# A change to a kernel

A Trainium2 kernel in raw Bass. Each change is traced through the code before it is run; then its result is given, and at the end why.

## The inputs

From the reference program:

~~~python
kernel_name = 'mk_gnn_preln_d2_gnn_r8_997d68'
~~~

The reference program's inputs, by name, type and shape:

~~~text
x: float32 [6250, 128]
src: int32 [100000]
dst: int32 [100000]
edge_attr_128: float32 [100000, 128]
L0_gnn_W1: float32 [2, 128, 128]
L0_gnn_b1: float32 [2, 128]
L0_gnn_gamma: float32 [2, 128]
L0_gnn_beta: float32 [2, 128]
L0_gnn_W2: float32 [2, 128, 128]
L0_gnn_b2: float32 [2, 128]
L1_gnn_w1a: float32 [128, 128]
L1_gnn_b1a: float32 [128]
L1_gnn_w1b: float32 [128, 128]
L1_gnn_b1b: float32 [128]
L1_gnn_eps1: float32 []
L1_gnn_w2a: float32 [128, 128]
L1_gnn_b2a: float32 [128]
L1_gnn_w2b: float32 [128, 128]
L1_gnn_b2b: float32 [128]
L1_gnn_eps2: float32 []
~~~

## The kernel

This version passes the check below. Parts that the changes do not touch are left out, as marked.

~~~python
from contextlib import ExitStack
from itertools import accumulate, groupby
from math import sqrt
import concourse.bass as bass
from concourse import mybir
ALU = mybir.AluOpType
ACT = mybir.ActivationFunctionType
AX_X = mybir.AxisListType.X
F32 = mybir.dt.float32
I32 = mybir.dt.int32
I16 = mybir.dt.int16
F16 = mybir.dt.float16
BF16 = mybir.dt.bfloat16
P = 128
NODES = 6250
EDGES = 100000
D = 128
EPP = 4
SUP = P * EPP
SUPERS = -(-EDGES // SUP)
TAIL_START = EDGES - SUP
OVERLAP = SUPERS * SUP - EDGES
SLOTS = 4
# ... lines 24 to 28 left out
BLOCKS = -(-NODES // P)
PADDED = BLOCKS * P
ACC = PADDED + WIN
GB = 4
GROUPS = -(-BLOCKS // GB)
# ... lines 34 to 38 left out
CHUNKS = COUNTED * EPP
# ... lines 40 to 68 left out
RING = 3
# ... lines 70 to 72 left out
RAW_CHUNKS = SLOTS * EPP
# ... lines 74 to 77 left out
    layer, k = divmod(n, TURNS)
# ... lines 79 to 89 left out
SPLIT = [(0, 13), (13, 25), (25, 37), (37, BLOCKS)]
HALF_B = SPLIT[1][1]
PARTS = 3
LN_EPS = 1e-5
BN_EPS = 1e-5
LAYERS = 4
assert SUPERS % SLOTS == 0 and OVERLAP % EPP == 0 and SECOND <= P
assert FIRST <= COUNTED < SUPERS and UNITS == KEPT and KEPT_TURNS % 2 == 1 and SKIP % 2 == 0
assert CB % 2 == 0 and IOTA <= 1024 and MOST_CHUNKS <= CELL_RING and EPP * D == 512
assert CBANKS == 4 and UPG * CW <= 512 and HALF_B * UPG >= CELL_RING * BLOCKS // 2
def group_blocks(g):
    return range(g * GB, min((g + 1) * GB, BLOCKS))
def group_cols(g):
    return g * GB * P, len(group_blocks(g)) * P
# ... lines 104 to 106 left out
def gnn_kernel(nc, x, src, dst, edge_attr, W1, b1, gamma, beta, W2, b2,
               w1a, b1a, w1b, b1b, eps1, w2a, b2a, w2b, b2b, eps2, out):
    with ExitStack() as ctx:
        ctx.enter_context(nc.allow_non_contiguous_dma(reason="columns of biases"))
        def sb(name, shape, dt=F32):
            return ctx.enter_context(nc.sbuf_tensor(name, shape, dt))
        def sem(name):
            return ctx.enter_context(nc.semaphore(name))
        count_store = nc.dram_tensor("count_store", [KEPT, P, CB], F16, kind="Internal").ap()
        table = nc.dram_tensor("node_table", [PADDED, D], F32, kind="Internal").ap()
        ident = sb("ident", [P, P])
        iota_c = sb("iota_c", [P, IOTA], I16)
        round_off = sb("round_off", [P, BLOCKS])
        ones_row = sb("ones_row", [1, P])
        w_first = sb("w_first", [P, LAYERS, D])
        w_second = sb("w_second", [P, LAYERS, D])
# ... lines 123 to 126 left out
        bias_last = sb("bias_last", [P, D])
# ... lines 128 to 130 left out
        hid = sb("hid", [P, PADDED])
        raw = hid[:, 0:4 * SUP].bitcast(I32).rearrange("p (t e) -> p t e", t=4)
        flt = hid[:, 4 * SUP:8 * SUP].rearrange("p (t e) -> p t e", t=4)
        src_c = hid[:, 8 * SUP:8 * SUP + CHUNKS].bitcast(I32).rearrange("p (s j) -> p s j", j=EPP)
        src_hi = hid[:, 8 * SUP + CHUNKS:8 * SUP + 2 * CHUNKS].bitcast(I32).rearrange("p (s j) -> p s j", j=EPP)
        cell_shift_f = hid[0:1, 8 * SUP + 2 * CHUNKS:8 * SUP + 3 * CHUNKS]
        RAW0 = 8 * SUP + 3 * CHUNKS + SUPERS
        raw_stats = hid[:, RAW0:RAW0 + 6 * RAW_CHUNKS].rearrange("p (c k) -> p c k", k=6)
        raw_tmp = hid[:, RAW0 + 6 * RAW_CHUNKS:RAW0 + 9 * RAW_CHUNKS].rearrange("p (k c) -> p k c", k=3)
# ... lines 140 to 145 stand in the diff
        loc_all = sb("loc_all", [P, SUPERS, EPP])
        base_f = hid[0:1, 8 * SUP + 3 * CHUNKS:8 * SUP + 3 * CHUNKS + SUPERS]
        pair_f = sb("pair_f", [1, PAIRED])
        spare = hid[0:1, 0:4 * SUP]
        unit_f = spare[:, 0:3 * KEPT].rearrange("o (k s) -> o k s", k=3)
# ... lines 151 to 154 left out
        reached_f = spare[:, PAIRED:PAIRED + BLOCKS]
# ... lines 156 to 161 left out
        rows_x = sb("rows_x", [P, BLOCKS, D])
        rows_h = sb("rows_h", [P, BLOCKS, D])
        acc = sb("acc", [P, ACC])
        hid_rows = hid[:, :].rearrange("p (b d) -> p b d", d=D)
        ln_tmp = sb("ln_tmp", [P, 3, BLOCKS])
        ln_neg_mean = sb("ln_neg_mean", [P, BLOCKS])
        ln_var = sb("ln_var", [P, BLOCKS])
        ln_rstd = sb("ln_rstd", [P, BLOCKS])
        bn_stats = sb("bn_stats", [P, GROUPS, 6])
# ... lines 171 to 176 left out
        xg = sb("xg", [P, 2, SLOTS, EPP, D])
        first_i = sb("first_i", [1, 2, WINDOWS], I32)
        hot = hid[:, 0:2 * SLOTS * EPP * WIN].rearrange("p (q u j w) -> p q u j w", q=2, u=SLOTS, j=EPP)
        late_hot = rows_h[:, :, :].rearrange("p b d -> p (b d)")[:, 0:2 * SLOTS * EPP * WIN].rearrange(
            "p (q c w) -> p q c w", q=2, w=WIN)
        cell_room = sb("cell_room", [P, max(UPG * HALF_B * CW, CELL_RING * CB)], F16)
        cells = cell_room[:, 0:CELL_RING * CB].rearrange("p (r c) -> p r c", c=CB)
        counts = [cell_room[:, 0:UPG * HALF_B * CW].rearrange("p (s c) -> p s c", s=UPG),
                  hid[:, :].bitcast(F16)[:, 0:UPG * (BLOCKS - HALF_B) * CW].rearrange("p (s c) -> p s c", s=UPG)]
        product = sb("product", [P, UPG, CW])
        count_out = sb("count_out", [P, 2, CB], F16)
# ... lines 188 to 193 stand in the diff
        RING0 = LN0 + 5 * D
        ea = xp_room[:, RING0:RING0 + 2 * RING * SLOTS * EPP * D].bitcast(F32).rearrange(
            "p (t u j d) -> p t u j d", t=RING, u=SLOTS, j=EPP)
        psG = ctx.enter_context(nc.psum_tensor("psG", [P, 4, 512], F32))
        psA = ctx.enter_context(nc.psum_tensor("psA", [P, 4, 512], F32))
        iota_bank = psG[:, 2, :].bitcast(I16)
        ea_stage = psG[:, 3, 0:EPP * D]
        params_loaded = sem("params_loaded")
        x_loaded = [sem(f"x_loaded{g}") for g in range(GROUPS)]
# ... lines 203 to 232 left out
        bias_added = sem("bias_added")
        rows_ready = sem("rows_ready")
        table_written = sem("table_written")
        cols_turned = sem("cols_turned")
        cols_ready = sem("cols_ready")
        first_done = sem("first_done")
        hid_ready = sem("hid_ready")
        bn_var_ready = sem("bn_var_ready")
        bn_std_ready = sem("bn_std_ready")
# ... lines 242 to 247 stand in the diff
        resid_ready = sem("resid_ready")
        hi_ready = sem("hi_ready")
        rest_ready = sem("rest_ready")
        mid_ready = sem("mid_ready")
# ... lines 252 to 262 left out
        ea_loaded = [sem(f"ea_loaded{t}") for t in range(RING)]
# ... lines 264 to 280 left out
        reduced = [sem(f"reduced{q}") for q in range(2)]
        added = sem("added")
        counts_used = [sem(f"counts_used{h}") for h in range(2)]
        products_out = sem("products_out")
# ... lines 285 to 291 stand in the diff
        CHUNK_ROWS = ((0, FIRST), (1, COUNTED - FIRST))
        STAT_COLS = ((0, 0, 0, 3, 2, 0), (1, 0, 3, 1, 0, 256), (2, 1, 0, 1, 1, 256), (3, 1, 1, 3, 3, 0))
        CHUNK_COLS = (((0, 0), (3, 400)), ((2, 0), (3, 432)))
        def load_rounds(eng):
            eng.wait_ge(rounds_ready, 1)
            return eng.value_load(plan_i[0:1, 0:1], min_val=1, max_val=BLOCKS)
# ... lines 298 to 312 left out
        def _(sp):
            def load_indices(arr, k, loaded):
                half = FIRST * SUP
                sp.dma_start(raw[:, k, :], arr[0:half].rearrange("(s e) -> s e", e=SUP)).then_inc(loaded, 16)
                sp.dma_start(raw[0:SECOND - 1, k + 1, :],
                             arr[half:half + (SECOND - 1) * SUP].rearrange("(s e) -> s e", e=SUP)).then_inc(loaded, 16)
                sp.dma_start(raw[SECOND - 1:SECOND, k + 1, :],
                             arr[TAIL_START:EDGES].rearrange("(s e) -> s e", s=1)).then_inc(loaded, 16)
            load_indices(src, 0, src_loaded)
            sp.wait_ge(pad_cleared, 1)
            for g in range(GROUPS):
                b0, nb = g * GB, len(group_blocks(g))
                if g < GROUPS - 1:
                    sp.dma_start(rows_x[:, b0:b0 + nb, :],
                                 x[b0 * P:(b0 + nb) * P, :].rearrange("(b p) d -> p b d", p=P)).then_inc(x_loaded[g], 16)
                else:
                    sp.dma_start(rows_x[0:LAST_BLOCK, b0, :], x[b0 * P:NODES, :]).then_inc(x_loaded[g], 16)
            load_indices(dst, 2, dst_loaded)
            for l in range(2):
                sp.dma_start(w_first[:, l, :], W1[l]).then_inc(params_loaded, 16)
                sp.dma_start(w_second[:, l, :], W2[l]).then_inc(params_loaded, 16)
                for dst_col, a in ((bias_first[:, l:l + 1], b1), (bias_second[:, l:l + 1], b2),
                                   (bn_gamma[:, l:l + 1], gamma), (bn_beta[:, l:l + 1], beta)):
                    sp.dma_start(dst_col, a[l:l + 1, :].rearrange("o d -> d o")).then_inc(params_loaded, 16)
            for k, a in enumerate((w1a, w1b, w2a, w2b)):
                sp.dma_start(w_rows[:, k, :], a).then_inc(params_loaded, 16)
# ... lines 339 to 344 stand in the diff
            def load_turn(n):
                k, t = n % TURNS, n % RING
                e0 = k * SLOTS * SUP
                most = SLOTS - 1
                sp.dma_start(ea[:, t, 0:most, :, :].rearrange("p u j d -> p u (j d)"),
# ... lines 350 to 352 left out
                sp.dma_start(ea[:, t, most, :, :].rearrange("p j d -> p (j d)"),
                             edge_attr[e1:e1 + SUP, :].rearrange("(p j) d -> p (j d)", j=EPP)
                             ).then_inc(ea_loaded[t], 16)
            def store_table(version):
                for g in range(GROUPS):
                    b0, nb = g * GB, len(group_blocks(g))
                    sp.wait_ge(rows_ready, version * LG + g + 1)
                    sp.dma_start(table_b[:, b0:b0 + nb, :], rows_h[:, b0:b0 + nb, :]).then_inc(table_written, 16)
            def edges(layer):
                for n in range(layer * TURNS, (layer + 1) * TURNS):
                    for k in units_in(turn_chunks(n)):
                        sp.wait_ge(count_evicted, k + 1)
                        sp.dma_start(count_store[k], count_out[:, k % 2, :]).then_inc(count_stored[k % 2], 16)
                    if n + RING < EDGE_TURNS:
                        sp.wait_ge(scattered[n % 2], sp.snap(rounds * (n // 2 + 1) + 1))
                        load_turn(n + RING)
            def load_half(layer, k, h):
                group = 0 if isinstance(k, int) else sp.snap(k * use).with_bounds(min_val=0, max_val=LEFT_PAIRS)
                n = sp.snap(k + groups_before(layer, pairs) + 1)
                b = (slice(0, HALF_B * CW), slice(HALF_B * CW, CB))[h]
                sp.wait_ge(counts_used[h], n)
                sp.dma_start(counts[h][:, :, :],
                             count_store[bass.DynSlice(group * UPG, UPG), :, b].rearrange("s p c -> p s c")
                             ).then_inc(counts_loaded[h], 16)
            def load_counts(layer):
                sp.wait_ge(parts_ready, (layer - 1) * NSPLIT)
                load_half(layer, 0, 1)
                with sp.Fori(0, pairs) as k:
# ... lines 381 to 384 left out
            for n in range(1, RING):
                load_turn(n)
            rounds = load_rounds(sp)
# ... lines 388 to 390 left out
            skipped, pairs, use = load_plan(sp)
            sp.wait_ge(cells_used, CHUNKS)
            for h in range(2):
                sp.wait_ge(count_stored[h], 16 * len(range(h, UNITS, 2)))
# ... lines 395 to 400 left out
            for g in range(GROUPS):
                b0, nb = g * GB, len(group_blocks(g))
                sp.wait_ge(rows_ready, LAYERS * LG + g + 1)
                if g < GROUPS - 1:
                    sp.dma_start(out[b0 * P:(b0 + nb) * P, :].rearrange("(b p) d -> p b d", p=P),
                                 rows_h[:, b0:b0 + nb, :]).then_inc(out_written, 16)
                else:
                    sp.dma_start(out[b0 * P:NODES, :], rows_h[0:LAST_BLOCK, b0, :]).then_inc(out_written, 16)
            sp.wait_ge(out_written, 16 * GROUPS)
        @block.gpsimd
        def _(pool):
            nc.gpsimd.memset(rows_x[:, BLOCKS - 1, :], 0.0).then_inc(pad_cleared, 1)
            nc.gpsimd.memset(acc[:, PADDED:ACC], 0.0).then_inc(consts_made, 1)
            nc.gpsimd.memset(small_eps[:, :], LN_EPS).then_inc(consts_made, 1)
            nc.gpsimd.memset(ident[:, :], 0.0).then_inc(consts_made, 1)
# ... lines 416 to 423 left out
            for layer in range(2):
                if layer == 1:
                    pool.wait_ge(table_written, 16 * GROUPS * 2)
                for n in range(layer * TURNS, (layer + 1) * TURNS):
                    if n == RAW_TURNS:
                        pool.wait_ge(table_written, 16 * GROUPS)
# ... lines 430 to 441 left out
            for layer in range(2, LAYERS):
                pool.wait_ge(table_written, 16 * GROUPS * (layer + 1))
# ... lines 444 to 459 left out
        def _(act):
# ... lines 461 to 466 left out
            def norm_rows(q, version):
                act.wait_ge(ln_var_ready, q + 1)
                act.activation(ln_rstd[:, :], ln_var[:, :], ACT.Sqrt, bias=small_eps[:, 0:1]).then_inc(ln_std_ready, 1)
                if version > 0:
                    act.wait_ge(table_written, 16 * LG * version)
# ... lines 472 to 490 left out
            def stage_attributes(i):
                n, u = divmod(i, SLOTS)
                if u == 0:
                    act.wait_ge(ea_loaded[n % RING], 32 * (n // RING + 1))
                act.copy(ea_stage, ea[:, n % RING, u, :, :].rearrange("p j d -> p (j d)")).then_inc(ea_staged, 1)
# ... lines 496 to 525 left out
            def counted_edges(layer):
# ... lines 527 to 532 left out
                def product_out(k, adds):
# ... lines 534 to 536 left out
                    act.copy(product[:, :, :], psA[:, 0, 0:UPG * CW].rearrange("p (s c) -> p s c", s=UPG)
# ... lines 538 to 544 left out
            def split_features(layer):
                for c in range(NSPLIT + 1):
                    if c < NSPLIT:
                        a, b = SPLIT[c]
                        act.wait_ge(rows_ready, (layer + 1) * LG)
                        act.activation(xp[:, a:b, 0, :], rows_h[:, a:b, :], ACT.Copy,
# ... lines 551 to 555 left out
            def hidden(layer, g):
                c0, w = group_cols(g)
                act.wait_ge(first_done, layer * LG + g + 1)
                bank = g % 4 if layer != 2 else g % 2
                act.activation(hid[:, c0:c0 + w], psG[:, bank, 0:w], ACT.Identity if layer < 2 else ACT.Relu,
                               bias=bias_first[:, layer:layer + 1]).then_inc(hid_ready, 1)
            def second_out(layer, g):
                c0, w = group_cols(g)
                act.wait_ge(second_done, layer * LG + g + 1)
                act.activation(acc[:, c0:c0 + w], psA[:, g % 4, 0:w], ACT.Relu,
                               bias=bias_second[:, layer:layer + 1]).then_inc(next_ready, 1)
# ... lines 567 to 575 stand in the diff
                if layer < 2:
                    for g in range(GROUPS):
                        hidden(layer, g)
                    act.wait_ge(bn_var_ready, layer + 1)
# ... lines 580 to 586 stand in the diff
                        act.activation(hid[:, c0:c0 + w], hid[:, c0:c0 + w], ACT.Relu, bias=bn_shift[:, 0:1],
                                       scale=bn_scale[:, 0:1]).then_inc(act_ready, 1)
# ... lines 589 to 595 stand in the diff
                c0, w = group_cols(g)
                act.wait_ge(cols_turned, g + 1)
                act.copy(acc[:, c0:c0 + w], psG[:, g % 4, 0:w]).then_inc(cols_ready, 1)
            centre_raw(0)
            act.wait_ge(weights_turned, 1)
            for k in range(4):
                dst_w = (w_first, w_second)[k % 2]
                act.copy(dst_w[:, 2 + k // 2, :], psG[:, 1, k * P:(k + 1) * P]).then_inc(weights_ready, 1)
            centre_raw(1)
            act.wait_ge(params_loaded, PARAMS)
# ... lines 606 to 619 left out
        def _(dve):
            steps = [0]
            def link(ins):
                steps[0] += 1
                ins.then_inc(vec, 1)
                dve.wait_ge(vec, steps[0])
# ... lines 626 to 630 left out
            def stats_of(g):
                for b in group_blocks(g):
                    last = nc.vector.bn_stats(ln_stats[:, b, :], rows_x[:, b, :])
                return last
            def norm_rows(q):
                mean = lambda k: ln_stats[:, :, 3 * k + 1]
                sq = lambda k: ln_stats[:, :, 3 * k + 2]
                nc.vector.tensor_tensor(ln_tmp[:, 0, :], mean(0), mean(1), ALU.add)
                nc.vector.tensor_tensor(ln_tmp[:, 1, :], mean(0), mean(1), ALU.subtract)
                link(nc.vector.tensor_tensor(ln_tmp[:, 2, :], sq(0), sq(1), ALU.add))
                nc.vector.tensor_scalar(ln_neg_mean[:, :], ln_tmp[:, 0, :], -0.5, None, ALU.mult)
                link(nc.vector.scalar_tensor_tensor(out=ln_var[:, :], in0=ln_tmp[:, 1, :], scalar=0.25,
                                                    in1=ln_tmp[:, 1, :], op0=ALU.mult, op1=ALU.mult))
                nc.vector.scalar_tensor_tensor(out=ln_var[:, :], in0=ln_tmp[:, 2, :], scalar=1.0 / D,
                                               in1=ln_var[:, :], op0=ALU.mult, op1=ALU.add).then_inc(ln_var_ready, 1)
                for g in range(CENTRED[q], GROUPS):
                    for b in group_blocks(g):
                        last = nc.vector.tensor_scalar(rows_h[:, b, :], rows_x[:, b, :], ln_neg_mean[:, b:b + 1], 0.0,
# ... lines 649 to 653 left out
                for g in range(GROUPS + LAG):
                    if g < GROUPS:
                        b0, nb = g * GB, len(group_blocks(g))
                        if g < CENTRED[q]:
                            dve.wait_ge(centred, q * CENTRED[0] + g + 1)
                        nc.vector.tensor_tensor(rows_h[:, b0:b0 + nb, :], rows_h[:, b0:b0 + nb, :],
                                                ln_rstd[:, b0:b0 + nb].unsqueeze(2).broadcast_to((P, nb, D)),
                                                ALU.mult).then_inc(rows_ready, 1)
                    if q == 1 and g >= LAG:
                        c0, w = group_cols(g - LAG)
                        dve.wait_ge(cols_turned, LG + g - LAG + 1)
                        nc.vector.tensor_scalar(acc[:, c0:c0 + w], psG[:, (g - LAG) % 4, 0:w], one_eps[:, 0:1], None,
                                                ALU.mult).then_inc(cols_ready, 1)
            def raw_statistics(n):
# ... lines 668 to 681 left out
                nc.vector.scalar_tensor_tensor(out=raw_var, in0=raw_tmp[:, 2, :], scalar=1.0 / D,
                                               in1=raw_var, op0=ALU.mult, op1=ALU.add).then_inc(raw_var_ready, 1)
# ... lines 684 to 703 left out
            def clear_windows(layer):
                if layer == 0:
                    dve.wait_ge(weights_ready, 4)
                dve.wait_ge(rows_ready, (layer + 1) * LG)
# ... lines 708 to 719 left out
            def windows_of(layer, n, r):
# ... lines 721 to 725 left out
                nc.vector.tensor_scalar(first_i[:, q, :], pair_f[:, pair0:pair0 + WINDOWS],
                                        round_off[0:1, bass.DynSlice(r, 1)], float(NODES),
                                        ALU.add, ALU.min).then_inc(firsts_set[q], 1)
                loc = loc_all[:, super0:super0 + SLOTS, :].rearrange("p s j -> p (s j)")
                nc.vector.scalar_tensor_tensor(
                    out=hot[:, q, :, :, :].rearrange("p u j w -> p (u j) w"),
                    in0=loc.unsqueeze(2).broadcast_to((P, SLOTS * EPP, WIN)),
                    scalar=round_off[:, bass.DynSlice(r, 1)],
                    in1=iota_bank[:, 0:WIN].unsqueeze(1).broadcast_to((P, SLOTS * EPP, WIN)),
                    op0=ALU.subtract, op1=ALU.is_equal).then_inc(hot_set[q], 1)
            def chunk_rows(n):
# ... lines 737 to 742 left out
                elif hots(n) > 2:
                    dve.wait_ge(cells_used, [c for t in range(n - RAW_TURNS) for c in turn_chunks(t)][-1] + 1)
                nc.vector.tensor_tensor(
                    src_hot[:, slot, 0:len(chunks), :],
                    iota_bank[:, 0:P].unsqueeze(1).broadcast_to((P, len(chunks), P)),
                    src_lo_all[:, chunks[0]:chunks[-1] + 1].unsqueeze(2).broadcast_to((P, len(chunks), P)),
                    ALU.is_equal).then_inc(src_hot_ready, 1)
            def chunk_cells(c):
                if c >= CELL_RING:
                    dve.wait_ge(cells_used, c - CELL_RING + 1)
                for h in range(2):
                    nc.vector.tensor_scalar(cells[:, c % CELL_RING, h * IOTA:(h + 1) * IOTA], iota_bank[:, 0:IOTA],
                                            float(h * IOTA), cell_all[:, c:c + 1], ALU.add, ALU.is_equal
                                            ).then_inc(cells_ready, 1)
            def slot_sum(n, u):
                dve.wait_ge(ea_staged, (n - RAW_TURNS) * SLOTS + u + 1)
                dve.wait_ge(gathered[n % 2][u], 16 * EPP * (n // 2 + 1))
                nc.vector.tensor_tensor(ea[:, n % RING, u, :, :].rearrange("p j d -> p (j d)"), ea_stage,
                                        xg[:, n % 2, u, :, :].rearrange("p j d -> p (j d)"),
# ... lines 762 to 767 stand in the diff
                        for c in slot_chunks(n, u):
# ... lines 769 to 774 stand in the diff
                        for u in range(SLOTS):
                            slot_sum(RAW_TURNS, u)
                end = (layer + 1) * TURNS
                for h, q in enumerate((end % 2, 1 - end % 2)):
# ... lines 779 to 788 left out
            def late_windows(layer, k, q):
# ... lines 790 to 793 left out
                with dve.Fori(0, rounds) as r:
                    add_late_windows(q, dve.snap(m + r), dve.snap(r * WINDOWS + a))
                    nc.vector.tensor_scalar(first_i[:, q, :], pair_f[:, bass.DynSlice(pair0, WINDOWS)],
                                            round_off[0:1, bass.DynSlice(r, 1)], float(NODES),
                                            ALU.add, ALU.min).then_inc(firsts_ready[q], 1)
                    loc = loc_all[:, bass.DynSlice(super0, SLOTS), :].rearrange("p s j -> p (s j)")
                    nc.vector.scalar_tensor_tensor(
                        out=late_hot[:, q, :, :], in0=loc.unsqueeze(2).broadcast_to((P, SLOTS * EPP, WIN)),
                        scalar=round_off[:, bass.DynSlice(r, 1)],
                        in1=iota_bank[:, 0:WIN].unsqueeze(1).broadcast_to((P, SLOTS * EPP, WIN)),
                        op0=ALU.subtract, op1=ALU.is_equal).then_inc(hot_ready[q], 1)
            def add_units(layer, k, adds):
# ... lines 806 to 809 left out
                for w, first in enumerate(firsts):
                    dve.wait_ge(added, dve.snap(adds + (w + 1)))
                    window_add(product[:, w, :], first, CW).then_inc(added, 1)
            def counted_edges(layer):
                dve.wait_ge(table_written, 16 * LG * (layer + 1))
# ... lines 815 to 829 left out
            def split_features(layer):
                for c in range(NSPLIT + 1):
                    if c < NSPLIT:
                        a, b = SPLIT[c]
                        dve.wait_ge(hi_ready, (layer - 2) * NSPLIT + c + 1)
                        nc.vector.scalar_tensor_tensor(out=hid_rows[:, a:b, :], in0=rows_h[:, a:b, :],
                                                       scalar=use_counts[:, 0:1], in1=xp[:, a:b, 0, :],
                                                       op0=ALU.mult, op1=ALU.subtract).then_inc(rest_ready, 1)
                    if c > 0:
                        a, b = SPLIT[c - 1]
# ... lines 840 to 845 stand in the diff
                        c0, _ = group_cols(g)
                        dve.wait_ge(hid_ready, layer * LG + g + 1)
                        last = nc.vector.bn_stats(bn_stats[:, g, :], hid[:, c0:c0 + real_cols(g)])
                    last.then_inc(bn_step, 1)
# ... lines 850 to 852 left out
                    nc.vector.reciprocal(bn_tmp[:, :], bn_std[:, :]).then_inc(bn_step, 1)
                    dve.wait_ge(bn_step, 4 * layer + 2)
                    nc.vector.tensor_tensor(bn_scale[:, :], bn_tmp[:, :], bn_gamma[:, layer:layer + 1], ALU.mult).then_inc(bn_step, 1)
                    dve.wait_ge(bn_step, 4 * layer + 3)
# ... lines 857 to 863 stand in the diff
                            dve.wait_ge(rows_turned, layer * LG + g + 1)
                            nc.vector.tensor_tensor(rows_x[:, b0:b0 + nb, :], rows_x[:, b0:b0 + nb, :],
                                                    psG[:, g % 4, 0:nb * P].rearrange("p (b d) -> p b d", d=D), ALU.add
                                                    ).then_inc(resid_ready, 1)
                        if g > 0:
                            dve.wait_ge(resid_ready, g)
                            last = stats_of(g - 1)
                    link(last)
                elif layer == 3:
                    dve.wait_ge(table_written, 16 * LG * LAYERS)
                    dve.wait_ge(bias_added, 1)
                    for g in range(GROUPS):
                        b0, nb = g * GB, len(group_blocks(g))
                        dve.wait_ge(second_done, layer * LG + g + 1)
                        nc.vector.tensor_tensor(rows_h[:, b0:b0 + nb, :], rows_x[:, b0:b0 + nb, :],
# ... lines 879 to 897 stand in the diff
                                                    ALU.mult).then_inc(acc_scaled, 1)
            dve.wait_ge(pad_cleared, 1)
            for g in range(GROUPS):
                dve.wait_ge(x_loaded[g], 16)
                last = stats_of(g)
            link(last)
            norm_rows(0)
            dve.wait_ge(dst_loaded, 48)
            for h, rows in halves:
# ... lines 907 to 910 left out
                link(nc.vector.tensor_copy(f, raw[0:rows, 2 + h, :]))
                nc.vector.tensor_reduce(chunk[:, 0:EPP], by_chunk, AX_X, ALU.min)
                link(nc.vector.tensor_reduce(chunk[:, EPP:2 * EPP], by_chunk, AX_X, ALU.max))
                nc.vector.tensor_reduce(st[:, 0:1], chunk[:, 0:EPP], AX_X, ALU.min)
                link(nc.vector.tensor_reduce(st[:, 1:2], chunk[:, EPP:2 * EPP], AX_X, ALU.max))
                nc.vector.tensor_tensor(st[:, 2:3], st[:, 1:2], st[:, 0:1], ALU.subtract).then_inc(stat_ready, 1)
                nc.vector.tensor_scalar(f, f, st[:, 0:1], None, ALU.subtract).then_inc(loc_float, 1)
# ... lines 918 to 925 left out
            link(nc.vector.tensor_copy(base_f[:, :], psA[0:1, 0, 0:SUPERS]))
            pair = lambda t, k, n: t[:, 0:2 * n].rearrange("o (u k) -> o u k", k=2)[:, :, k]
            nc.vector.tensor_tensor(pair_f[:, :], pair(base_f, 0, PAIRED), pair(base_f, 1, PAIRED), ALU.min)
            link(nc.vector.tensor_tensor(last_f[:, :], base_f[:, :], psA[0:1, 1, 0:SUPERS], ALU.add))
            link(nc.vector.tensor_tensor(pair_last_f[:, :], pair(last_f, 0, PAIRED), pair(last_f, 1, PAIRED), ALU.max))
            for k in range(2):
                nc.vector.tensor_tensor(pair(shift_f, k, PAIRED), pair(base_f, k, PAIRED), pair_f[:, :],
                                        ALU.subtract).then_inc(shift_ready, 1)
            link(nc.vector.tensor_tensor(pair_last_f[:, :], pair_last_f[:, :], pair_f[:, :], ALU.subtract))
            link(nc.vector.tensor_reduce(plan_f[:, 0:1], pair_last_f[:, :], AX_X, ALU.max))
            dve.wait_ge(more_consts, 3)
            link(nc.vector.tensor_scalar(reached_f[:, :], round_off[0:1, :], plan_f[:, 0:1], None, ALU.is_le))
            link(nc.vector.tensor_reduce(plan_f[:, 1:2], reached_f[:, :], AX_X, ALU.add))
# ... lines 939 to 942 left out
            for k, m, j, nj, bank, at in STAT_COLS:
                nc.vector.tensor_copy(by_super[:, m, :, j:j + nj],
                                      psA[0:1, bank, at:at + nj * COUNTED].rearrange("o (j s) -> o s j", j=nj)
# ... lines 946 to 953 left out
            for k0, nk, c0, m in UNIT_RUNS:
                nc.vector.tensor_copy(cell_shift_f[:, c0:c0 + nk * m].rearrange("o (u c) -> o u c", c=m),
                                      unit_f[:, 0, k0:k0 + nk].unsqueeze(2).broadcast_to((1, nk, m))).then_inc(unit_step, 1)
            nc.vector.tensor_copy(unit_i[:, :], unit_f[:, 0, :])
            nc.vector.tensor_tensor(unit_f[:, 2, :], unit_f[:, 1, :], unit_f[:, 0, :], ALU.subtract).then_inc(unit_step, 1)
            dve.wait_ge(unit_step, len(STAT_COLS) + 3 * len(UNIT_RUNS) + 1)
            nc.vector.tensor_tensor(cell_shift_f.rearrange("o (s j) -> o s j", j=EPP),
                                    base_f[:, 0:COUNTED].unsqueeze(2).broadcast_to((1, COUNTED, EPP)),
                                    cell_shift_f.rearrange("o (s j) -> o s j", j=EPP), ALU.subtract).then_inc(cell_shift_ready, 1)
            link(nc.vector.tensor_reduce(plan_f[:, 2:3], unit_f[:, 2, :], AX_X, ALU.max))
# ... lines 964 to 966 left out
            nc.vector.tensor_scalar(plan_i[:, 1:2], plan_f[:, 3:4], float(SKIP), None, ALU.mult).then_inc(plan_ready, 1)
            nc.vector.tensor_scalar(plan_i[:, 2:3], plan_f[:, 3:4], -float(SKIP // 2), float(TURNS // 2), ALU.mult,
                                    ALU.add).then_inc(plan_ready, 1)
            raw_sums(1)
            dve.wait_ge(flag_turned, 1)
            nc.vector.tensor_copy(use_counts[:, :], psA[:, 2, 0:1]).then_inc(flag_ready, 1)
            dve.wait_ge(chunks_turned, 2)
            for h, rows in CHUNK_ROWS:
                bank, at = CHUNK_COLS[0][h]
                nc.vector.tensor_copy(src_c[:, h * FIRST:h * FIRST + rows, :].rearrange("p s j -> p j s"),
                                      psG[:, bank, at:at + EPP * rows].rearrange("p (j s) -> p j s", j=EPP)).then_inc(src_cells, 1)
# ... lines 978 to 982 left out
            for h, rows in CHUNK_ROWS:
                bank, at = CHUNK_COLS[1][h]
                part = slice(h * FIRST, h * FIRST + rows)
                nc.vector.scalar_tensor_tensor(
                    out=cell_all[:, :].rearrange("p (s j) -> p j s", j=EPP)[:, :, part],
                    in0=src_hi.rearrange("p s j -> p j s")[:, :, part], scalar=float(CW),
                    in1=psG[:, bank, at:at + EPP * rows].rearrange("p (j s) -> p j s", j=EPP),
                    op0=ALU.mult, op1=ALU.add).then_inc(src_cells, 1)
            dve.wait_ge(src_cells, 6)
            dve.wait_ge(cell_shift_turned, 2)
            for bank in range(2):
                part = slice(bank * 512, min(CHUNKS, (bank + 1) * 512))
                nc.vector.tensor_tensor(cell_all[:, part], cell_all[:, part], psA[:, bank, 0:part.stop - part.start],
                                        ALU.add).then_inc(src_cells, 1)
            dve.wait_ge(src_cells, 8)
            dve.wait_ge(shift_turned, 1)
            link(nc.vector.tensor_tensor(loc_all[:, :, :], loc_all[:, :, :],
                                         psG[:, 1, 0:SUPERS].unsqueeze(2).broadcast_to((P, SUPERS, EPP)), ALU.add))
            link(nc.vector.memset(loc_all[0:OVERLAP // EPP, SUPERS - 1, :], -1.0))
            dve.wait_ge(params_loaded, PARAMS)
            for k in range(2):
                link(nc.vector.tensor_scalar(one_eps[:, k:k + 1], eps_col[:, k:k + 1], 1.0, None, ALU.add))
# ... lines 1005 to 1009 left out
            dve.wait_ge(more_consts, 3)
            for layer in range(LAYERS):
                if layer in (0, 2):
                    dve.wait_ge(cols_ready, (layer // 2 + 1) * LG)
# ... lines 1014 to 1020 stand in the diff
                    edges(layer)
                else:
                    split_features(layer)
                    counted_edges(layer)
# ... lines 1025 to 1028 left out
        def _(pe):
# ... lines 1030 to 1035 left out
            def turn_indices(tables, ready, bank0, done):
                for h, rows in ((0, FIRST), (1, SECOND)):
                    pe.wait_ge(ready, h + 1)
                    for j in range(EPP):
                        last = nc.tensor.transpose(psG[:, bank0 + h, j * P:j * P + rows],
                                                   flt[0:rows, tables + h, j::EPP], ident[0:rows, 0:rows])
# ... lines 1042 to 1044 left out
            def turn_rows(q):
                for g in range(GROUPS):
                    pe.wait_ge(rows_ready, (0, 2)[q] * LG + g + 1)
                    if g >= 4:
                        pe.wait_ge(cols_ready, q * LG + g - 3)
                    for k, b in enumerate(group_blocks(g)):
                        last = nc.tensor.transpose(psG[:, g % 4, k * P:(k + 1) * P], rows_h[:, b, :], ident[:, :])
                    last.then_inc(cols_turned, 1)
            def build_counts(n):
                chunks = turn_chunks(n)
                for i, c in enumerate(chunks):
# ... lines 1056 to 1062 left out
                    for bank in range(CBANKS):
                        c0 = bank * 512
                        w = min(512, CB - c0)
                        last = nc.tensor.matmul(psA[:, bank, 0:w], src_hot[:, hots(n) % 2, i, :],
                                                cells[:, c % CELL_RING, c0:c0 + w], start=(c == first), stop=(c == end - 1))
                    last.then_inc(cells_used, 1)
            def edge_windows(layer, n):
                q, t = n % 2, n % RING
# ... lines 1071 to 1085 left out
            def multiply_counts(layer, k, h):
                out_cols = psA[:, 0, 0:UPG * CW].rearrange("p (s c) -> p s c", s=UPG)
# ... lines 1088 to 1092 left out
                blocks = (range(0, HALF_B), range(HALF_B, BLOCKS))[h]
                for i, b in enumerate(blocks):
                    for part in range(PARTS):
                        last = nc.tensor.matmul(out_cols, xp[:, b, part, :], counts[h][:, :, i * CW:(i + 1) * CW],
                                                start=(b == 0 and part == 0), stop=(b == BLOCKS - 1 and part == PARTS - 1))
                last.then_inc(counts_used[h], 1)
            def late_windows(layer, k, q):
# ... lines 1100 to 1102 left out
                with pe.Fori(0, rounds) as r:
                    pe.wait_ge(hot_ready[q], pe.snap(m + r))
                    for h, slots in enumerate(HALVES):
# ... lines 1106 to 1121 left out
            def mlp(layer):
                if layer < 2:
                    pe.wait_ge(window_added, pe.snap(rounds * ((layer + 1) * TURNS * WINDOWS) + ((layer + 1) * 2 * WINDOWS + 1)))
                    pe.wait_ge(count_evicted, LAYER_UNITS[layer])
                else:
                    pe.wait_ge(added, pe.snap(adds_before(layer + 1, pairs, rounds) + 1))
# ... lines 1128 to 1138 stand in the diff
                            first_product(layer, g, g % 2, 2)
                        if LAG <= g < GROUPS + LAG:
                            second_product(layer, g - LAG)
                        if g >= 2 * LAG:
                            to_rows(layer, g - 2 * LAG, 2 + g % 2, 2)
                else:
                    for g in range(GROUPS + LAG):
                        if g < GROUPS:
                            first_product(layer, g, g % 4, 4)
                        if g >= LAG:
                            last_product(layer, g - LAG)
            def first_product(layer, g, bank, banks):
                c0, w = group_cols(g)
                if g >= banks:
                    pe.wait_ge(hid_ready, layer * LG + g - banks + 1)
                nc.tensor.matmul(psG[:, bank, 0:w], w_first[:, layer, :], acc[:, c0:c0 + w],
                                 start=True, stop=True).then_inc(first_done, 1)
            def second_product(layer, g):
                c0, w = group_cols(g)
                pe.wait_ge(act_ready if layer < 2 else hid_ready, layer * LG + g + 1)
                if g >= 4:
# ... lines 1160 to 1165 stand in the diff
                    pe.wait_ge(rows_ready, LAYERS * LG + g - 3)
                for k, b in enumerate(group_blocks(g)):
                    last = nc.tensor.matmul(psA[:, g % 4, k * P:(k + 1) * P], hid[:, b * P:(b + 1) * P],
                                            w_second[:, layer, :], start=True, stop=True)
                last.then_inc(second_done, 1)
# ... lines 1171 to 1177 stand in the diff
                    last = nc.tensor.transpose(psG[:, bank, k * P:(k + 1) * P], acc[:, b * P:(b + 1) * P], ident[:, :])
                last.then_inc(rows_turned, 1)
            turn_rows(0)
            pe.wait_ge(params_loaded, PARAMS)
            pe.wait_ge(cols_ready, LG)
            for k in range(4):
                last = nc.tensor.transpose(psG[:, 1, k * P:(k + 1) * P], w_rows[:, k, :], ident[:, :])
# ... lines 1185 to 1187 left out
            for h, rows in ((0, FIRST), (1, SECOND)):
                for k, col in ((0, 0), (1, 2)):
                    last = nc.tensor.matmul(psA[0:1, k, h * FIRST:h * FIRST + rows], win_stat[0:rows, h, col:col + 1],
                                            ident[0:rows, 0:rows], start=(h == 0), stop=True, skip_group_check=True)
            for h, rows in CHUNK_ROWS:
                for k, m, j, nj, bank, at in STAT_COLS:
                    for i in range(nj):
                        c0 = at + i * COUNTED + h * FIRST
                        col = m * EPP + j + i
                        last = nc.tensor.matmul(psA[0:1, bank, c0:c0 + rows], chunk_stat[0:rows, h, col:col + 1],
                                                ident[0:rows, 0:rows], start=(h == 0), stop=True, skip_group_check=True)
# ... lines 1199 to 1205 left out
            for k in range(2):
                for h, rows in CHUNK_ROWS:
                    bank, at = CHUNK_COLS[k][h]
                    for j in range(EPP):
                        last = nc.tensor.transpose(psG[:, bank, at + j * rows:at + (j + 1) * rows],
                                                   flt[0:rows, 2 * k + h, j * P:(j + 1) * P], ident[0:rows, 0:rows])
                last.then_inc(chunks_turned, 1)
            pe.wait_ge(cell_shift_ready, 1)
            for bank in range(2):
                part = slice(bank * 512, min(CHUNKS, (bank + 1) * 512))
                nc.tensor.matmul(psA[:, bank, 0:part.stop - part.start], ones_row[0:1, :], cell_shift_f[0:1, part],
                                 start=True, stop=True).then_inc(cell_shift_turned, 1)
            pe.wait_ge(flag_ready, 1)
            nc.tensor.matmul(psA[:, 2, 0:1], ones_row[0:1, :], plan_f[0:1, 3:4], start=True, stop=True).then_inc(flag_turned, 1)
# ... lines 1220 to 1249 left out
~~~

## The check

Each version is built for the chip and then run in the instruction-level simulator with its race detector on. The run must end, and the outputs must be finite and agree with the reference within bounds. A version can fail by a data race, a semaphore race, a deadlock, NaN or inf, wrong values, a read of memory that it has not written, or a refusal by the build. The simulator fills memory that was never written with NaN and refuses most reads of bytes that still belong to an earlier tile. The race detector takes semaphore waits and drains, with what follows from them, as order. Queue order serves between TensorE's matmuls and transposes, except in the row-tile case below; on another engine it does not order a compute instruction's write after an earlier compute instruction's read, whatever the distance. It also counts as data races, when nothing orders them, two engines on one PSUM bank and 32-partition quadrant, reads included; two matmuls from different row tiles of one tiling mode into one bank and quadrant; and two Pool instructions in which different Q7 cores both read or both write the same 16 partitions, the cores being counted from each operand's start partition. A wait on an engine's compute instruction covers its earlier compute instructions. Most reads of SBUF or PSUM bytes last written under another tensor's name are refused, padding included.

## Change 1, to the kernel above

~~~diff
--- before.py
+++ after.py
@@ -140,6 +140,8 @@
         raw_neg_mean = hid[:, RAW0 + 9 * RAW_CHUNKS:RAW0 + 10 * RAW_CHUNKS]
         raw_var = hid[:, RAW0 + 10 * RAW_CHUNKS:RAW0 + 11 * RAW_CHUNKS]
         raw_rstd = hid[:, RAW0 + 11 * RAW_CHUNKS:RAW0 + 12 * RAW_CHUNKS]
+        BIAS0 = RAW0 + 12 * RAW_CHUNKS
+        bias_rows = hid[0:PARTS, BIAS0:BIAS0 + D]
         chunk_stat = sb("chunk_stat", [P, 2, 2 * EPP])
         win_stat = sb("win_stat", [P, 2, 3])
         src_all = sb("src_all", [P, SUPERS + SLOTS, EPP], I32)
@@ -188,6 +190,10 @@
         xp_room = sb("xp_room", [P, BLOCKS * PARTS * D], BF16)
         xp = xp_room[:, :].rearrange("p (b q d) -> p b q d", q=PARTS, d=D)
         w_rows = xp_room[:, 0:8 * D].bitcast(F32).rearrange("p (k d) -> p k d", d=D)
+        bias_split = xp_room[0:PARTS, 0:PARTS * D].rearrange("p (q d) -> p q d", q=PARTS)
+        bias_rest = xp_room[0:PARTS, PARTS * D:(PARTS + 2) * D].bitcast(F32)
+        bias_parts = xp_room[0:PARTS, (PARTS + 2) * D:(PARTS + 3) * D]
+        part_ones = xp_room[0:PARTS, (PARTS + 3) * D:(PARTS + 4) * D]
         src_hot = xp_room[:, 8 * D:(8 + 2 * MOST_CHUNKS) * D].bitcast(F16).rearrange("p (h j d) -> p h j d", h=2, d=D)
         LN0 = (8 + 2 * MOST_CHUNKS) * D
         ln_stats = xp_room[:, LN0:LN0 + 12 * BLOCKS].bitcast(F32).rearrange("p (b k) -> p b k", k=6)
@@ -242,6 +248,8 @@
         bn_ready = sem("bn_ready")
         act_ready = sem("act_ready")
         second_done = sem("second_done")
+        row_product_done = sem("row_product_done")
+        bias_parts_ready = sem("bias_parts_ready")
         next_ready = sem("next_ready")
         rows_turned = sem("rows_turned")
         acc_scaled = sem("acc_scaled")
@@ -285,7 +293,7 @@
         hot_ready = [sem(f"hot_ready{q}") for q in range(2)]
         table_b = table.rearrange("(b p) d -> p b d", p=P)
         LG = GROUPS
-        PARAMS = 16 * (2 * 6 + 4 + 3 + 1 + 2)
+        PARAMS = 16 * (2 * 6 + 4 + 3 + 1 + 2 + 1)
         CENTRED = (GROUPS - 4, GROUPS)
         LAG = 2
         NSPLIT = len(SPLIT)
@@ -339,6 +347,7 @@
             for dst_col, a in ((bias_first[:, 2:3], b1a), (bias_second[:, 2:3], b1b), (bias_first[:, 3:4], b2a)):
                 sp.dma_start(dst_col, a.rearrange("(d o) -> d o", o=1)).then_inc(params_loaded, 16)
             sp.dma_start(bias_last[:, :], b2b.rearrange("(o d) -> o d", o=1).broadcast_to((P, D))).then_inc(params_loaded, 16)
+            sp.dma_start(bias_rows, b2[0:1, :].broadcast_to((PARTS, D))).then_inc(params_loaded, 16)
             for k, a in enumerate((eps1, eps2)):
                 sp.dma_start(eps_col[:, k:k + 1],
                              a.rearrange("(o e) -> o e", o=1).broadcast_to((P, 1))).then_inc(params_loaded, 16)
@@ -567,9 +576,9 @@
             def rows_out(layer, g):
                 b0, nb = g * GB, len(group_blocks(g))
                 if g == 0:
-                    act.wait_ge(table_written, 16 * LG * (1, None, 3)[layer])
+                    act.wait_ge(table_written, 16 * LG * 3)
                 act.wait_ge(rows_turned, layer * LG + g + 1)
-                bank = g % 4 if layer != 2 else 2 + g % 2
+                bank = 2 + g % 2
                 act.copy(rows_h[:, b0:b0 + nb, :], psG[:, bank, 0:nb * P].rearrange("p (b d) -> p b d", d=D)
                          ).then_inc(rows_ready, 1)
             def mlp(layer):
@@ -580,7 +589,7 @@
                     act.activation(bn_std[:, :], bn_mv[:, 1:2], ACT.Sqrt, bias=small_eps[:, 0:1]).then_inc(bn_std_ready, 1)
                     act.wait_ge(bn_ready, layer + 1)
                     act.wait_ge(hid_ready, (layer + 1) * LG)
-                behind = (LAG + 2, LAG - 1, 2 * LAG + 1, 0)[layer]
+                behind = (GROUPS, LAG - 1, 2 * LAG + 1, 0)[layer]
                 for g in range(GROUPS + behind):
                     if g < GROUPS and layer < 2:
                         c0, w = group_cols(g)
@@ -589,7 +598,7 @@
                     elif g < GROUPS:
                         hidden(layer, g)
                     if g >= behind and layer != 3:
-                        (second_out if layer == 1 else rows_out)(layer, g - behind)
+                        (second_out if layer < 2 else rows_out)(layer, g - behind)
             act.wait_ge(consts_made, 4)
             norm_rows(0, 0)
             for g in range(GROUPS):
@@ -762,6 +771,8 @@
                                         ALU.add).then_inc(summed, 1)
             def edges(layer):
                 clear_windows(layer)
+                if layer == 1:
+                    dve.wait_ge(next_ready, LG)
                 for n in range(layer * TURNS, (layer + 1) * TURNS):
                     chunk_rows(n)
                     for u in range(SLOTS):
@@ -769,6 +780,8 @@
                             chunk_cells(c)
                         if n > RAW_TURNS:
                             slot_sum(n, u)
+                    if n == RING + 1:
+                        split_bias()
                     with dve.Fori(0, rounds) as r:
                         windows_of(layer, n, r)
                     if n == 0:
@@ -840,6 +853,16 @@
                         dve.wait_ge(mid_ready, (layer - 2) * NSPLIT + c)
                         nc.vector.tensor_tensor(xp[:, a:b, 2, :], hid_rows[:, a:b, :], xp[:, a:b, 1, :],
                                                 ALU.subtract).then_inc(parts_ready, 1)
+            def split_bias():
+                link(nc.vector.tensor_copy(bias_split[:, 0, :], bias_rows))
+                link(nc.vector.tensor_tensor(bias_rest, bias_rows, bias_split[:, 0, :], ALU.subtract))
+                link(nc.vector.tensor_copy(bias_split[:, 1, :], bias_rest))
+                link(nc.vector.tensor_tensor(bias_split[:, 2, :], bias_rest, bias_split[:, 1, :], ALU.subtract))
+                link(nc.vector.tensor_scalar(bias_parts, bias_split[:, 0, :], ident[0:PARTS, 0:1], None, ALU.mult))
+                for k in range(1, PARTS):
+                    link(nc.vector.scalar_tensor_tensor(out=bias_parts, in0=bias_split[:, k, :], scalar=ident[0:PARTS, k:k + 1],
+                                                        in1=bias_parts, op0=ALU.mult, op1=ALU.add))
+                nc.vector.memset(part_ones, 1.0).then_inc(bias_parts_ready, 1)
             def mlp(layer):
                 if layer < 2:
                     for g in range(GROUPS):
@@ -857,7 +880,15 @@
                     nc.vector.tensor_tensor(bn_tmp[:, :], bn_mv[:, 0:1], bn_scale[:, :], ALU.mult).then_inc(bn_step, 1)
                     dve.wait_ge(bn_step, 4 * layer + 4)
                     nc.vector.tensor_tensor(bn_shift[:, :], bn_beta[:, layer:layer + 1], bn_tmp[:, :], ALU.subtract).then_inc(bn_ready, 1)
-                if layer == 1:
+                if layer == 0:
+                    dve.wait_ge(table_written, 16 * LG)
+                    for g in range(GROUPS):
+                        b0, nb = g * GB, len(group_blocks(g))
+                        dve.wait_ge(row_product_done, g + 1)
+                        nc.vector.tensor_scalar(rows_h[:, b0:b0 + nb, :],
+                                                psA[:, g % 4, 0:nb * P].rearrange("p (b d) -> p b d", d=D), 0.0, None,
+                                                ALU.max).then_inc(rows_ready, 1)
+                elif layer == 1:
                     for g in range(GROUPS + 1):
                         if g < GROUPS:
                             b0, nb = g * GB, len(group_blocks(g))
@@ -879,19 +910,18 @@
                                                 psA[:, g % 4, 0:nb * P].rearrange("p (b d) -> p b d", d=D), ALU.add
                                                 ).then_inc(rows_ready, 1)
                 else:
-                    if layer == 2:
-                        nc.vector.tensor_tensor(rows_x[:, :, :], rows_x[:, :, :],
-                                                bias_last[:, :].unsqueeze(1).broadcast_to((P, BLOCKS, D)),
-                                                ALU.add).then_inc(bias_added, 1)
+                    nc.vector.tensor_tensor(rows_x[:, :, :], rows_x[:, :, :],
+                                            bias_last[:, :].unsqueeze(1).broadcast_to((P, BLOCKS, D)),
+                                            ALU.add).then_inc(bias_added, 1)
                     behind = LAG + 1
-                    for g in range(GROUPS + (behind if layer == 2 else 0)):
+                    for g in range(GROUPS + behind):
                         if g < GROUPS:
                             c0, w = group_cols(g)
                             dve.wait_ge(second_done, layer * LG + g + 1)
                             nc.vector.tensor_scalar(acc[:, c0:c0 + w], psA[:, g % 4, 0:w],
                                                     bias_second[:, layer:layer + 1], 0.0,
                                                     ALU.add, ALU.max).then_inc(next_ready, 1)
-                        if layer == 2 and g >= behind:
+                        if g >= behind:
                             c0, w = group_cols(g - behind)
                             dve.wait_ge(rows_turned, layer * LG + g - behind + 1)
                             nc.vector.tensor_scalar(acc[:, c0:c0 + w], acc[:, c0:c0 + w], one_eps[:, 1:2], None,
@@ -1014,7 +1044,6 @@
                     dve.wait_ge(consts_made, 4)
                 elif layer == 1:
                     skipped, pairs, use = load_plan(dve)
-                    dve.wait_ge(next_ready, 1 * LG)
                 else:
                     dve.wait_ge(acc_scaled, LG)
                 if layer < 2:
@@ -1128,11 +1157,19 @@
                 if layer < 2:
                     for g in range(GROUPS):
                         first_product(layer, g, g % 4, 4)
-                    for g in range(GROUPS + LAG):
-                        if g < GROUPS:
+                    if layer == 0:
+                        pe.wait_ge(bias_parts_ready, 1)
+                        for g in range(GROUPS):
+                            row_product(g)
+                        pe.wait_ge(rows_ready, 2 * LG)
+                        for g in range(GROUPS):
                             second_product(layer, g)
-                        if g >= LAG:
-                            to_rows(layer, g - LAG, (g - LAG) % 4, 4)
+                    else:
+                        for g in range(GROUPS + LAG):
+                            if g < GROUPS:
+                                second_product(layer, g)
+                            if g >= LAG:
+                                to_rows(layer, g - LAG, (g - LAG) % 4, 4)
                 elif layer == 2:
                     for g in range(GROUPS + 2 * LAG):
                         if g < GROUPS:
@@ -1160,6 +1197,18 @@
                     pe.wait_ge(next_ready, layer * LG + g - 3)
                 nc.tensor.matmul(psA[:, g % 4, 0:w], w_second[:, layer, :], hid[:, c0:c0 + w],
                                  start=True, stop=True).then_inc(second_done, 1)
+            def row_product(g):
+                blocks = group_blocks(g)
+                pe.wait_ge(act_ready, g + 1)
+                if g >= 4:
+                    pe.wait_ge(rows_ready, LG + g - 3)
+                nc.tensor.matmul(psA[:, g % 4, 0:len(blocks) * P], part_ones,
+                                 bias_parts.unsqueeze(1).broadcast_to((PARTS, len(blocks), D)),
+                                 start=True, stop=False, skip_group_check=True)
+                for k, b in enumerate(blocks):
+                    last = nc.tensor.matmul(psA[:, g % 4, k * P:(k + 1) * P], hid[:, b * P:(b + 1) * P], w_second[:, 0, :],
+                                            start=False, stop=True, skip_group_check=True)
+                last.then_inc(row_product_done, 1)
             def last_product(layer, g):
                 pe.wait_ge(hid_ready, layer * LG + g + 1)
                 if g >= 4:
@@ -1171,7 +1220,7 @@
             def to_rows(layer, g, bank, banks):
                 pe.wait_ge(next_ready, layer * LG + g + 1)
                 if g >= banks:
-                    pe.wait_ge(resid_ready if layer == 1 else rows_ready, {0: 1, 1: 0, 2: 3}[layer] * LG + g - banks + 1)
+                    pe.wait_ge(resid_ready if layer == 1 else rows_ready, {1: 0, 2: 3}[layer] * LG + g - banks + 1)
                 else:
                     pe.wait_ge(hid_ready, (layer + 1) * LG if layer < 2 else layer * LG + g + 1)
                 for k, b in enumerate(group_blocks(g)):
~~~

### Trace

1. Hunks, in order.
- `bias_rows`: 3 x 128 in `hid` from `BIAS0`.
- `bias_split`, `bias_rest`, `bias_parts`, `part_ones`: views of `xp_room`, columns 0 to 896, over `w_rows`.
- Semaphores `row_product_done` and `bias_parts_ready`; `PARAMS` grows by one DMA, and SP issues that DMA.
- Act: `rows_out` now only for layer 2, `second_out` for layers 0 and 1, `behind` = `GROUPS` in layer 0.
- DVE: `next_ready` wait moved inside `edges(1)` after `clear_windows`; `split_bias()` at n = 4; layer 0 evicts `psA` to `rows_h`; the last branch is now only layer 2.
- PE: layer 0 runs `row_product`, then `second_product`, with no `to_rows`.

2. Does `bias_rows` fit in `hid`? PADDED = 49*128 = 6272, SUPERS = 196 and RAW_CHUNKS = 16. BIAS0 = 4096 + 3*CHUNKS + 196 + 192 with CHUNKS = 4*COUNTED, so the end is 4612 + 12*COUNTED. COUNTED is defined in omitted lines. `CHUNK_COLS` packs the second part of one table at column 400 and of the next at 432 in bank 3, so if FIRST is 128, 4*(COUNTED-128) is at most 32 and COUNTED at most 136. The end is then at most 6244, below 6272.

3. Can `hot` overwrite the bias before turn 4? `hot` ends at column 32*WIN. WIN's definition is omitted; it would have to exceed 181 to reach a bias at 5828 or more (180 to reach COUNTED = 128's BIAS0 of 6020 is not enough). Correction: with COUNTED 128 BIAS0 is 4096+1536+196+192 = 6020, so WIN must exceed 188. `round_off` has BLOCKS columns, which does not give WIN. Nothing printed shows an overlap. `raw_rstd` ends exactly at BIAS0.

4. DMA count: 12 + 4 + 3 + 1 + 2, plus the new one, matches `PARAMS`. DVE executes `dve.wait_ge(params_loaded, PARAMS)` before its layer loop, so the bias has landed under the name `hid` before `split_bias`. Later writers of those bytes: Act's `hidden(0, g)` follows PE's `window_added` wait, which follows DVE's turn 4.

5. `xp_room`: `bias_split` 0:384, `bias_rest` 384:640 (128 fp32), `bias_parts` 640:768, `part_ones` 768:896. All lie below 1024, where `src_hot` starts. PE's transposes read `w_rows` there; Act's copies follow `weights_turned`, and `clear_windows(0)` has `dve.wait_ge(weights_ready, 4)`. So the reads are over before turn 4. `ident` is finished too, by the same chain.

6. `split_bias` runs only at n = 4, since layer 1 has n from 49 to 97. Every dependent operation goes through `link`, whose wait covers the read after write on DVE; the Trainium skill says program order alone does not. It stands outside the `Fori`, so the static `steps` count holds. In partition k the scalars `ident[0:3, k:k+1]` keep only part k: row 0 gets split 0, row 1 split 1, row 2 split 2. Products by 0 or 1 are exact, and the three bf16 parts restore fp32 accuracy. Both SBUF inputs start at partition 0. The closing memset increments `bias_parts_ready`, and completion covers the earlier writes.

7. `row_product`: the bf16 matmul of K = 3 with ones puts the bias in columns 0:512 (g = 12: one block, 128 columns). Start clears the bank's bits and sets these columns; the Trainium skill's PSUM page says matmuls without the first flag then add. Blocks k = 0..3 add `hid` block by `w_second[:, 0, :]` into 128 disjoint columns each. Output fp32, 2 KiB, one bank. The K = 3 tile sits at row 0 and K = 128 takes the full array: not two row tiles of one mode. The passing code's 128-row and short `chunk_stat` matmuls likewise share a bank. The moving operand is 3-D while the output is flat; element counts agree, and no printed line shows a stricter builder check.

8. Banks: `row_product(4)` waits `rows_ready` LG+1, which DVE raises after evicting group 0. g = 8 waits LG+5, group 4. g = 12 waits LG+9, group 8. Correct. Before g = 0, `mlp` waits `count_evicted`, so `psA` is free of counts. Then `rows_ready` 2*LG (26) lets `second_product` use `psA`; g = 12 waits `next_ready` 9, Act's group 8.

9. Could DVE's `rows_h` write race the table store or PE? `dve.wait_ge(table_written, 16 * LG)` covers all 13 stores of version 0. PE's `turn_rows(0)` reads precede `cols_ready`, which DVE waited for at layer 0. `store_table(1)` starts from `rows_ready` LG+g+1, after layer 0's gathers have been consumed.

10. Removed waits: PE once waited `next_ready` up to LG in `to_rows(0)`; now it stops at 9. Can PE's layer 1 `build_counts` hit `psA` while Act still reads groups 9 to 12? Its operands `src_hot` and `cells` in layer 1 come from DVE after `dve.wait_ge(next_ready, LG)`. PE's wait lines there are omitted, but the matmul needs `src_hot_ready` for data, so Act's reads are over.

11. The moved wait: only `clear_windows(1)` now runs before it. Its body is partly omitted. It waits `rows_ready` 2*LG. If it writes `psG`, is that free? PE's last `psG` writes in layer 0 are the first products, and Act's reads of them raise `hid_ready`, which DVE awaited for every g in the statistics loop. So the loss of `rows_out(0)` leaves no late `psG` reader. `hot` writes into `hid` come in `windows_of`, after `next_ready` LG, and `second_done` 13 lies behind that, so PE has read all of `hid`. Window additions to `acc` also follow Act's writes.

12. Deadlock? PE waits for Act's `act_ready` (from `bn_ready`, DVE) and DVE's evictions; DVE waits only for `row_product_done` and the version 0 stores. Next PE passes 26; Act, done with 13 activations, serves `second_out` 0..12; DVE waits `next_ready` 13. No cycle.

13. Other layers: `rows_ready` totals 1, 2, 3, 4, 5 times LG as before. `next_ready` gets 13 from Act in each of layers 0 and 1, then DVE in layer 2. `rows_out` keeps 16*LG*3 and banks 2+g%2; `to_rows` keeps entries 0 and 3. The layer 2 DVE branch is unchanged in effect. Act's `acc` writes in layer 0 follow `second_done`, behind PE's reads of `acc`.

14. Forecast: no fault found in the printed lines. The riskiest access is PE's reuse of `psA` in layer 1 after losing `to_rows`' wait; `dve.wait_ge(next_ready, LG)` before the first `chunk_rows(n)` closes it. Remaining doubts are the unseen body of `clear_windows` and the room in `hid`. The version should pass.

Verdict before the run: it passes the check (chance of passing: 85 in 100).

### Result

The version deadlocked.

~~~text
DeadlockException: Deadlock detected!
simulate(): machine quiescent with 37 timeline(s) still parked — deadlock:
  core 0 I-18005: parked on SemWait { wait: SyncWait { sync_type: semaphore, id: 159, ant_name: Some("rows_turned"), wait_mode: sem_ge_imm, wait_value: Some(14), wait_reg: None }, receive_overhead_ns: 7 }
  core 0 I-27322: parked on SemWait { wait: SyncWait { sync_type: semaphore, id: 161, ant_name: Some("resid_ready"), wait_mode: sem_ge_imm, wait_value: Some(1), wait_reg: None }, receive_overhead_ns: 29 }
[cut]
~~~

## Trying a fix

The message shows two parked waits: I-18005 on `rows_turned` at 14 and I-27322 on `resid_ready` at 1; the rest is cut. Only `to_rows` raises `rows_turned`, and the change took its 13 calls out of layer 0. In layer 1 DVE still waits for `layer * LG + g + 1`, 13 + 0 + 1 = 14. PE turns groups 0 to 3, raising the count to 4, then group 4 waits for `resid_ready` 0 + 4 - 4 + 1 = 1, which DVE raises only after its wait. Neither can move. The `rows_turned` waits in layer 2, in Act's `rows_out` and in DVE's last branch, are 13 too high as well. A repair can count from layer 1. Lowering the three waits does so without restoring the removed transposes.

~~~diff
--- before.py
+++ after.py
@@ -578,5 +578,5 @@
                 if g == 0:
                     act.wait_ge(table_written, 16 * LG * 3)
-                act.wait_ge(rows_turned, layer * LG + g + 1)
+                act.wait_ge(rows_turned, (layer - 1) * LG + g + 1)
                 bank = 2 + g % 2
                 act.copy(rows_h[:, b0:b0 + nb, :], psG[:, bank, 0:nb * P].rearrange("p (b d) -> p b d", d=D)
@@ -893,5 +893,5 @@
                         if g < GROUPS:
                             b0, nb = g * GB, len(group_blocks(g))
-                            dve.wait_ge(rows_turned, layer * LG + g + 1)
+                            dve.wait_ge(rows_turned, (layer - 1) * LG + g + 1)
                             nc.vector.tensor_tensor(rows_x[:, b0:b0 + nb, :], rows_x[:, b0:b0 + nb, :],
                                                     psG[:, g % 4, 0:nb * P].rearrange("p (b d) -> p b d", d=D), ALU.add
@@ -924,5 +924,5 @@
                         if g >= behind:
                             c0, w = group_cols(g - behind)
-                            dve.wait_ge(rows_turned, layer * LG + g - behind + 1)
+                            dve.wait_ge(rows_turned, (layer - 1) * LG + g - behind + 1)
                             nc.vector.tensor_scalar(acc[:, c0:c0 + w], acc[:, c0:c0 + w], one_eps[:, 1:2], None,
                                                     ALU.mult).then_inc(acc_scaled, 1)
~~~

Layer 1 now waits for 1 to 13 and layer 2 for 14 to 26, which are the counts that `to_rows` gives group by group, so each wait still covers its own transposes. The other counters keep their totals: `second_done`, `next_ready` and `rows_ready` still gain 13 in layer 0. The risk left is a wait on `rows_turned` in a line left out, or a race or wrong value that the deadlock hid. Both seem unlikely. Chance of passing: 86 in 100.

The patched version passed the check.

The run confirms that the lowered waits let the kernel finish with correct outputs, though the patched version was not run on a chip. The patch cures the fault: each wait names its own group's transposes, no order is added, and nothing of the change is given up. All three printed waits on `rows_turned` are mended. The layer 2 edits were not tested alone.

## Why change 1 failed

The deciding rule is arithmetic in the code: a `wait_ge` above every reachable count never ends. Before the change, `to_rows` ran 13 times in each of layers 0, 1 and 2, so a wait value built on `layer * LG` matched the increments. A chip would be harmed too: the Trainium skill's page on hangs names unsatisfiable semaphore waits as a cause.

The trace in hindsight. Step 13 went wrong. It called the layer 2 DVE branch "unchanged in effect" and checked the totals of `rows_ready` and `next_ready`, but not of `rows_turned`. Step 10 listed the waits that went with layer 0's `to_rows` and not the increment it carried. Step 12's "No cycle" covered layer 0 only; the `mlp` of layer 1 was never walked. The forecast of step 14, that the version should pass, was therefore false.

Three printed places would have shown the fault: `last.then_inc(rows_turned, 1)` in `to_rows`, PE's new `if layer == 0:` branch that does not call it, and the unchanged `dve.wait_ge(rows_turned, layer * LG + g + 1)`.

Step 3 is also muddled. With COUNTED at 128, 5828 is `RAW0`, not `BIAS0`, and `hot` passes 5828 only when WIN exceeds 182, not 181; its corrected 6020 and 188 stand. The bias placement was not the fault, and the patched version passed with it unchanged.

To carry over. When a change removes calls to a helper that increments a semaphore, recount that semaphore and check every wait on it, in the later layers too.
